# A change to a kernel

A Trainium2 kernel in Tile for eight cores. Each change is traced through the code before it is run; then its result is given, and at the end why.

## The kernel

This version passes the check below. Lines that stand in the diff are not repeated here, as marked.

~~~python
import numpy as np
import concourse.bass as bass
import concourse.tile as tile
from concourse import mybir
BF = mybir.dt.bfloat16
F32 = mybir.dt.float32
AF = mybir.ActivationFunctionType
OP = mybir.AluOpType
AX = mybir.AxisListType
NG, NJ = 5, 3
W = 280
UW = 269
SCALE = 8.0 ** -0.5
LN_SCALE = float(2.0 ** 20)
def input_shard_spec():
    b = ("core_a", "core_b")
    return {"x": (b, "hbm", None), "ctx_2048": (b, None, None), "fside_S_0": ("hbm",)}
def kernel(tc, ins, outs):
    nc = tc.nc
    out = outs[0]
    x, ctx, fs = ins["x"], ins["ctx_2048"], ins["fside_S_0"]
# ... lines 22 to 36 stand in the diff
        maskt = sb.tile([128, 4], F32, name="maskt")
        xt = sb.tile([128, 160], BF, name="xt")
        WQ = sb.tile([80, 2, 160], BF, name="WQ")
        WK = sb.tile([128, 2, 160], BF, name="WK")
        WVI = sb.tile([128, 2, 164], BF, name="WVI")
        WKI = sb.tile([128, 2, 160], BF, name="WKI")
        WVP = sb.tile([128, 2, 160], BF, name="WVP")
        WW = sb.tile([48, 5, 160], BF, name="WW")
# ... lines 45 to 87 stand in the diff
                    for r in range(4):
                        nc.tensor.matmul(q_ps[32 * r:32 * r + 32, g - lo, :], WQ[:, a, 32 * g:32 * g + 32], xT[:, a, :],
                                         start=(a == 0), stop=(a == 1), tile_position=(0, 32 * r), skip_group_check=True)
# ... lines 91 to 97 stand in the diff
        def transposes(s, tps, engs):
            for eh in range(2):
                for c in range(4):
                    nc.tensor.transpose(tps[eh][:, c, :], EC[0][:, 4 * s + c, 8:264].rearrange("p (e a) -> p a e", a=2)[:, eh, :], eye[:])
                engs[eh](ETs[s][:, eh], tps[eh])
        vcopy, acopy = nc.vector.tensor_copy, nc.scalar.copy
        def kproj(s, gs, kp, copy):
            for i, g in enumerate(gs):
                for eh in range(2):
                    for r in range(4):
                        nc.tensor.matmul(kp[32 * r:32 * r + 32, i, :], WK[:, eh, 32 * g:32 * g + 32],
                                         ETs[s][:, eh, r, :], start=(eh == 0), stop=(eh == 1),
                                         tile_position=(0, 32 * r), skip_group_check=True)
            copy(KG[gs[0]][:, s, :], kp[:, 0, :])
# ... lines 112 to 193 stand in the diff
                for eh in range(2):
                    for r in range(4):
# ... lines 196 to 232 stand in the diff
        ipn = sb.tile([128, 4], F32, name="ipn")
        lnb = sb.tile([128, 1], F32, name="lnb")
        nc.gpsimd.memset(lnb[:], float(0.5 * np.log(LN_SCALE)))
        lnh = sb.tile([128, 1], F32, name="lnh")
        nc.gpsimd.memset(lnh[:], float(0.5 * np.log(LN_SCALE) + np.log(0.5)))
        ones = sb.tile([128, 128], BF, name="ones")
        nc.gpsimd.memset(ones[:], 1.0)
        sq = sb.tile([128, 2, 4], BF, name="sq")
        nc.gpsimd.tensor_tensor(sq[:], ETT[:, :, 61:65], ETT[:, :, 61:65], OP.mult)
        def ip_setup():
            b = bank([128, 512], F32, "ips")
            ki = b[0:32, 0:40].rearrange("p (w g n) -> p w g n", w=2, g=5)
            for w, t in ((0, WKI), (1, WVP)):
                for g in range(NG):
                    for eh in range(2):
                        nc.tensor.matmul(ki[:, w, g, :], t[:, eh, 32 * g:32 * g + 32], ETT[:, eh, 61:65],
                                         start=(eh == 0), stop=(eh == 1), skip_group_check=True)
            for eh in range(2):
                nc.tensor.matmul(b[:, 48:52], ones[:], sq[:, eh, :], start=(eh == 0), stop=(eh == 1),
                                 skip_group_check=True)
            for j in range(4):
                nc.vector.tensor_scalar(KB[:, :, :, j, :], ki, maskt[0:32, j:j + 1], None, OP.mult)
            nc.vector.tensor_scalar(ipn[:], b[:, 48:52], 1e-24, None, OP.max)
            nc.scalar.activation(ipn[:], ipn[:], AF.Ln, scale=LN_SCALE)
            nc.scalar.activation(ipn[:], ipn[:], AF.Exp, scale=-0.5, bias=lnb[:])
            sip = b[:, 64:144]
            for g in range(NG):
# ... lines 260 to 331 stand in the diff
                nsq, rz, rz2, f, nm, zi = (st[:, i:i + 1] for i in range(6))
                nc.scalar.activation(junk[:], ub[:, e0:e0 + 256], AF.Square, accum_out=nsq)
                nc.vector.reciprocal(rz, ub[:, zc:zc + 1])
                nc.vector.tensor_scalar(Y[:, g, 8 * j:8 * j + 8], ub[:, vc:vc + 8], rz, None, OP.mult)
                nc.vector.tensor_tensor(rz2, rz, rz, OP.mult)
                nc.vector.tensor_scalar(f, nsq, rz2, 1e-24, OP.mult, OP.max)
                nc.scalar.activation(f, f, AF.Ln, scale=LN_SCALE)
                nc.scalar.activation(f, f, AF.Exp, scale=-0.5, bias=lnh[:])
                nc.vector.tensor_tensor(f, f, rz, OP.mult)
                fu = wk_pool.tile([128, 4], F32, name="ful", tag="ful", bufs=4)
                nc.vector.tensor_tensor(fu[:], ub[:, zc + 1:zc + 5], ipn[:], OP.mult)
                nc.vector.scalar_tensor_tensor(fu[:], fu[:], f, SIP[:, g, j, :], OP.mult, OP.add)
                nc.vector.tensor_reduce(nm, fu[:], AX.X, OP.max, negate=True)
# ... lines 345 to 390 stand in the diff
        nc.tensor.matmul(o_ps, yT[:, NG - 1, :], WW[:, NG - 1, :], start=False, stop=True)
        mine = sb.tile([128, 160], BF, name="mine")
        nc.vector.tensor_tensor(mine[:], o_ps, xb[:], OP.add)
        every = sb.tile([128, 8, 160], BF, name="every")
        with tc.collective(replica_groups=[list(range(8))], shared_outs=[every[:]], sems=1) as cc:
            (recv,) = cc.sems
            cc.remote_dma_broadcast_einops(every[:], mine[:], remote_sem=recv, repeat="R p f -> S p R f")
            cc.wait_inc(recv, 16, acquire=[every[:]])
        nc.sync.dma_start(out=out[:, :, :].rearrange("b (h p) o -> p (b h) o", p=128), in_=every[:])
~~~

## The check

Each version is built for the chip and then run in the instruction-level simulator with its race detector on. The run must end, and the outputs must be finite and agree with the reference within bounds. A version can fail by a data race, a semaphore race, a deadlock, NaN or inf, wrong values, a read of memory that it has not written, or a refusal by the build. The simulator fills memory that was never written with NaN and refuses most reads of bytes that still belong to an earlier tile. Tile gives a tile its slot at its first write; tiles of one tag take their slots in the order in which the code first writes them, while other ready work may be reordered; a deadlock over slots is found when the kernel is built.

## Change 1, to the kernel above

~~~diff
--- before.py
+++ after.py
@@ -22,15 +22,13 @@
     wq, wk, wv = ins["L0_xattn_W_q"], ins["L0_xattn_W_k"], ins["L0_xattn_W_v"]
     wki, wvi = ins["L0_xattn_W_k_ip"], ins["L0_xattn_W_v_ip"]
     wo, bo = ins["L0_xattn_W_out"], ins["L0_xattn_b_out"]
-    cc_ = (np.arange(128) % 32) // 8
-    mask_d = nc.inline_tensor((cc_[:, None] == np.arange(4)[None, :]).astype(np.float32), name="c_mask")
     from contextlib import ExitStack
     with ExitStack() as es:
         sb = es.enter_context(tc.tile_pool(name="sb", bufs=1))
         wk_pool = es.enter_context(tc.tile_pool(name="wkp", bufs=2))
         ps = es.enter_context(tc.tile_pool(name="ps", bufs=1, space=bass.MemoryType.PSUM))
-        def bank(shape, dt=F32, name="bk"):
-            return ps.tile(shape, dt, name=name, tag="u", bufs=4)
+        def bank(shape, dt=F32, name="bk", tag="ub"):
+            return ps.tile(shape, dt, name=name, tag=tag, bufs=2)
         EC = [sb.tile([128, 12, W], BF, name=f"EC{c}") for c in range(4)]
         main = ctx[0, 0:1536, :].rearrange("(p c) e -> p c e", c=12)
         eye = sb.tile([128, 128], BF, name="eye")
@@ -45,43 +43,46 @@
         fsb = sb.tile([128, 1], BF, name="fsb")
         bob = sb.tile([128, 160], BF, name="bob")
         tl = sb.tile([65, 256], BF, name="tl")
-        ET5 = sb.tile([128, 2, 5, W], BF, name="ET5")
+        ET5 = sb.tile([128, 10, W], BF, name="ET5")
         nc.scalar.preload_act_table_set("natural_log_exp_and_others")
         warm = sb.tile([128, 512], BF, name="warm")
         nc.vector.memset(warm[:], 0.0)
         nc.gpsimd.memset(eye[:], 1.0)
         nc.gpsimd.affine_select(eye[:], eye[:], [[-1, 128]], OP.is_equal, 0.0, base=0, channel_multiplier=1)
-        nc.sync.dma_start(out=xt[:], in_=x[0, :, :])
+        m16 = sb.tile([128, 4, 4], F32, name="m16")
+        nc.gpsimd.memset(m16[:], 1.0)
+        nc.gpsimd.affine_select(m16[:], m16[:], [[-8, 4], [-32, 4]], OP.is_ge, 0.0, base=0, channel_multiplier=1)
+        nc.gpsimd.affine_select(m16[:], m16[:], [[8, 4], [32, 4]], OP.is_ge, 0.0, base=7, channel_multiplier=-1)
+        nc.vector.tensor_reduce(maskt[:], m16[:], AX.X, OP.add)
+        nc.sync.dma_start(out=EC[0][:, 0:4, 8:264], in_=main[:, 0:4, :])
+        nc.scalar.dma_start(out=xt[:], in_=x[0, :, :])
+        nc.gpsimd.dma_start(out=tl[:], in_=ctx[0, 1536:1601, :])
         nc.sync.dma_start(out=WQ[:], in_=wq[:, :].rearrange("(p a) c -> p a c", a=2))
-        nc.sync.dma_start(out=EC[0][:, 0:4, 8:264], in_=main[:, 0:4, :])
-        nc.scalar.dma_start(out=maskt[:], in_=mask_d[:, :])
-        nc.sync.dma_start(out=WK[:], in_=wk[:, :].rearrange("(p a) c -> p a c", a=2))
+        nc.scalar.dma_start(out=WK[:], in_=wk[:, :].rearrange("(p a) c -> p a c", a=2))
         nc.sync.dma_start(out=EC[0][:, 4:8, 8:264], in_=main[:, 4:8, :])
-        nc.scalar.dma_start(out=tl[:], in_=ctx[0, 1536:1601, :])
         nc.scalar.dma_start(out=WVI[:, :, 0:160], in_=wv[:, :].rearrange("(p a) c -> p a c", a=2))
         nc.sync.dma_start(out=EC[0][:, 8:12, 8:264], in_=main[:, 8:12, :])
         nc.sync.dma_start(out=EC[1][:, :, 8:264], in_=main[:, :, :])
-        for j in range(4):
-            for hf in range(2):
-                nc.sync.dma_start(out=ET5[32 * j:32 * j + 32, hf, :, 8:264],
-                                  in_=ctx[0, 1536 + 32 * hf:1568 + 32 * hf, :].unsqueeze(1).to_broadcast([32, 5, 256]))
-        nc.gpsimd.dma_start(out=WKI[:], in_=wki[:, :].rearrange("(p a) c -> p a c", a=2))
-        nc.gpsimd.dma_start(out=WVP[:], in_=wvi[:, :].rearrange("(p a) c -> p a c", a=2))
-        nc.gpsimd.dma_start(out=WW[0:32, :, :], in_=wo[:, :].rearrange("(g p) o -> p g o", p=32))
-        nc.gpsimd.dma_start(out=fsb[:], in_=fs[:].rearrange("(p a) -> p a", a=1))
-        nc.gpsimd.dma_start(out=bob[:], in_=bo[:].partition_broadcast(128))
+        for k in range(2):
+            nc.sync.dma_start(out=ET5[64 * k:64 * k + 64, :, 8:264],
+                              in_=ctx[0, 1536:1600, :].unsqueeze(1).to_broadcast([64, 10, 256]))
+        nc.sync.dma_start(out=WKI[:], in_=wki[:, :].rearrange("(p a) c -> p a c", a=2))
+        nc.sync.dma_start(out=WVP[:], in_=wvi[:, :].rearrange("(p a) c -> p a c", a=2))
         nc.sync.dma_start(out=EC[2][:, :, 8:264], in_=main[:, :, :])
         nc.sync.dma_start(out=EC[3][:, :, 8:264], in_=main[:, :, :])
+        nc.sync.dma_start(out=WW[0:32, :, :], in_=wo[:, :].rearrange("(g p) o -> p g o", p=32))
+        nc.sync.dma_start(out=fsb[:], in_=fs[:].rearrange("(p a) -> p a", a=1))
+        nc.sync.dma_start(out=bob[:], in_=bo[:].partition_broadcast(128))
         for c in range(4):
             nc.gpsimd.memset(EC[c][:, :, 264:265], 1.0)
-        nc.gpsimd.memset(ET5[:, :, :, 264:265], 1.0)
-        wps = bank([128, 512], F32, "wps")
-        for _ in range(4):
-            nc.tensor.matmul(wps[:], warm[:, 0:128], warm[:], start=True, stop=True)
-        xT_ps = bank([80, 2, 128], BF, "xT_ps")
+        nc.gpsimd.memset(ET5[:, :, 264:265], 1.0)
+        wps = bank([128, 512], F32, "wps", "ua")
+        def warmup(k, n):
+            for _ in range(k):
+                nc.tensor.matmul(wps[:, 0:n], warm[:, 0:128], warm[:, 0:n], start=True, stop=True)
         xT = sb.tile([80, 2, 128], BF, name="xT")
         QR = sb.tile([128, 5, 128], BF, name="QR")
-        QB = sb.tile([128, 5, 4, 128], BF, name="QB")
+        QB = [sb.tile([128, 4, 128], BF, name=f"QB_{g}") for g in range(NG)]
         def qgroups(lo, hi, q_ps):
             for g in range(lo, hi):
                 for a in range(2):
@@ -91,7 +92,7 @@
             nc.vector.tensor_copy(QR[:, lo:hi, :], q_ps)
         def qmask(g):
             for j in range(4):
-                nc.vector.tensor_scalar(QB[:, g, j, :], QR[:, g, :], maskt[:, j:j + 1], None, OP.mult)
+                nc.vector.tensor_scalar(QB[g][:, j, :], QR[:, g, :], maskt[:, j:j + 1], None, OP.mult)
         ETs = [sb.tile([128, 2, 4, 128], BF, name=f"ET_{s}") for s in range(NJ)]
         KG = [sb.tile([128, NJ, 128], BF, name=f"KG_{g}") for g in range(NG)]
         VT = sb.tile([128, 12, 164], BF, name="VT")
@@ -112,82 +113,48 @@
         def slots(e, c0, c1):
             ap = EC[e][:, c0:c1, :]
             return bass.AP(tensor=ap.tensor, offset=ap.offset, ap=[ap.ap[0], [W, c1 - c0], [UW, 2], [1, 8]])
-        def vproj(c0, copy):
-            vp = bank([128, 3, 164], F32, "vp")
-            for i in range(3):
+        def vproj(c0, tag):
+            vp = bank([128, 2, 164], F32, "vp", tag)
+            for i in range(2):
                 c = c0 + i
                 for eh in range(2):
                     nc.tensor.matmul(vp[:, i, :], ETs[c // 4][:, eh, c % 4, :], WVI[:, eh, :],
                                      start=(eh == 0), stop=(eh == 1))
-            copy(VT[:, c0:c0 + 3, :], vp[:])
-        def fill_v(g, c0=0, c1=12):
-            for pr in range(2):
-                h = 4 * g + 2 * pr
-                nc.gpsimd.tensor_copy(slots(2 * (g % 2) + pr, c0, c1),
-                                      VT[:, c0:c1, 8 * h:8 * h + 16].rearrange("p c (k d) -> p c k d", k=2))
-        def fill_ip(cs, c0=0, c1=12):
-            for c in cs:
-                nc.gpsimd.tensor_copy(EC[c][:, c0:c1, 265:269], VT[:, c0:c1, 160:164])
+            vcopy(VT[:, c0:c0 + 2, :], vp[:])
+        def fill_v(g, pr, c0=0, c1=12):
+            h = 4 * g + 2 * pr
+            nc.gpsimd.tensor_copy(slots(2 * (g % 2) + pr, c0, c1),
+                                  VT[:, c0:c1, 8 * h:8 * h + 16].rearrange("p c (k d) -> p c k d", k=2))
+        def fill_ip(c, c0=0, c1=12):
+            nc.gpsimd.tensor_copy(EC[c][:, c0:c1, 265:269], VT[:, c0:c1, 160:164])
         PT = {}
         def scores(g, s):
             sc = ps.tile([128, 4, 512], F32, name="sc", tag="sc", bufs=1)
             for r in range(4):
                 nc.tensor.matmul(sc[:, r, :], KG[g][32 * r:32 * r + 32, s, :],
-                                 QB[32 * r:32 * r + 32, g].rearrange("p h s -> p (h s)"),
+                                 QB[g][32 * r:32 * r + 32].rearrange("p h s -> p (h s)"),
                                  start=True, stop=True, tile_position=(32 * r, 0))
-            pt = wk_pool.tile([128, 4, 4, 128], BF, name="pt", tag="pt", bufs=5)
+            pt = wk_pool.tile([128, 4, 4, 128], BF, name="pt", tag="pt", bufs=7)
             nc.scalar.activation(pt[:].rearrange("p r h s -> p r (h s)"), sc[:], AF.Exp, scale=SCALE)
             PT[g, s] = pt
         UB = {}
-        def umain(g, s):
-            if s == 0:
-                UB[g] = [bank([128, 512], F32, f"ub{j}") for j in range(4)]
-            for j in range(4):
+        PTT = {}
+        def umain(g, s, heads, stop=False):
+            for j in heads:
+                if s == 0:
+                    UB[g, j] = bank([128, 512], F32, f"ub{j}", "ua" if j < 2 else "ub")
                 e = EC[2 * (g % 2) + j // 2]
                 o = 0 if j % 2 == 0 else 8
                 for c in range(4):
-                    nc.tensor.matmul(UB[g][j][:, 0:UW], PT[g, s][:, c, j, :], e[:, 4 * s + c, o:o + UW],
-                                     start=(s == 0 and c == 0), stop=(s == NJ - 1 and c == 3))
-        def utail(g):
-            for half in range(2):
-                n = 32 if half == 0 else 29
-                for j in range(4):
-                    o = 0 if j % 2 == 0 else 8
-                    nc.tensor.matmul(UB[g][j][:, 0:UW], PTT["t"][32 * j:32 * j + n, half, g, :],
-                                     ET5[32 * j:32 * j + n, half, g, o:o + UW],
-                                     start=False, stop=False, tile_position=(32 * j, 0))
-        def half(n):
-            return bank([128, 4, 128], BF, n)
-        for a in range(2):
-            nc.tensor.transpose(xT_ps[:, a, :], xt[:].rearrange("p (c a) -> p a c", a=2)[:, a, :], eye[:])
-        vcopy(xT[:], xT_ps[:])
-        tp0 = [half("tp0")[:], half("tp0")[:]]
-        qgroups(0, 1, bank([128, 1, 128], F32, "q0")[:])
-        qmask(0)
-        transposes(0, tp0, (vcopy, acopy))
-        kproj(0, [0], bank([128, 1, 128], F32, "kp")[:], vcopy)
-        scores(0, 0)
-        transposes(1, [half("tp1")[:], half("tp1")[:]], (vcopy, acopy))
-        tt = bank([128, 2, 66], BF, "tt")
-        for eh in range(2):
-            nc.tensor.transpose(tt[:, eh, 0:65], tl[:].rearrange("p (e a) -> p a e", a=2)[:, eh, :], eye[0:65, 0:65])
-        ETT = sb.tile([128, 2, 65], BF, name="ETT")
-        nc.vector.tensor_copy(ETT[:], tt[:, :, 0:65])
-        nc.gpsimd.tensor_copy(WVI[:, :, 160:164], ETT[:, :, 61:65])
-        kproj(1, [0], bank([128, 1, 128], F32, "kp")[:], vcopy)
-        scores(0, 1)
-        transposes(2, [half("tp2")[:], half("tp2")[:]], (vcopy, acopy))
-        for c0 in (0, 3):
-            vproj(c0, vcopy)
-            fill_v(0, c0, c0 + 3)
-            fill_ip([0, 1], c0, c0 + 3)
-        kproj(2, [0], bank([128, 1, 128], F32, "kp")[:], vcopy)
-        scores(0, 2)
-        qgroups(1, 5, bank([128, 4, 128], F32, "q_ps")[:])
-        for c0 in (6, 9):
-            vproj(c0, vcopy)
-            fill_v(0, c0, c0 + 3)
-            fill_ip([0, 1], c0, c0 + 3)
+                    nc.tensor.matmul(UB[g, j][:, 0:UW], PT[g, s][:, c, j, :], e[:, 4 * s + c, o:o + UW],
+                                     start=(s == 0 and c == 0), stop=(stop and c == 3))
+        def utail(g, heads, stop=False):
+            for j in heads:
+                o = 0 if j % 2 == 0 else 8
+                k = 64 * (j % 2)
+                u = 2 * g + j // 2
+                nc.tensor.matmul(UB[g, j][:, 0:UW], PTT["t"][k:k + 61, u // 4, u % 4, :], ET5[k:k + 61, u, o:o + UW],
+                                 start=False, stop=stop, tile_position=(k, 0))
         def prep(g):
             kp = bank([128, NJ, 128], F32, "kp3")
             for s in range(NJ):
@@ -196,37 +163,75 @@
                         nc.tensor.matmul(kp[32 * r:32 * r + 32, s, :], WK[:, eh, 32 * g:32 * g + 32],
                                          ETs[s][:, eh, r, :], start=(eh == 0), stop=(eh == 1),
                                          tile_position=(0, 32 * r), skip_group_check=True)
-            nc.vector.tensor_copy(KG[g][:], kp[:])
+            vcopy(KG[g][:], kp[:])
             qmask(g)
-        KTB = sb.tile([64, 5, 4, 32], BF, name="KTB")
-        KTS = sb.tile([64, 5, 32], BF, name="KTS")
-        VTT = sb.tile([128, 2, 164], BF, name="VTT")
-        mis = bank([128, 512], F32, "mis")
-        kt_ps = mis[0:64, 328:488].rearrange("p (g t) -> p g t", g=5)
-        vt_ps = mis[:, 0:328].rearrange("p (h c) -> p h c", h=2)
+        warmup(5, 512)
+        xT_ps = bank([80, 2, 128], BF, "xT_ps", "ua")
+        tp0 = [bank([128, 4, 128], BF, "tp0")[:] for _ in range(2)]
+        transposes(0, tp0, (vcopy, acopy))
+        for a in range(2):
+            nc.tensor.transpose(xT_ps[:, a, :], xt[:].rearrange("p (c a) -> p a c", a=2)[:, a, :], eye[:])
+        vcopy(xT[:], xT_ps[:])
+        qgroups(0, 1, bank([128, 1, 128], F32, "q0", "ua")[:])
+        kproj(0, [0], bank([128, 1, 128], F32, "kp", "ua")[:], acopy)
+        qmask(0)
+        scores(0, 0)
+        tt = bank([128, 2, 66], BF, "tt", "ua")
+        for eh in range(2):
+            nc.tensor.transpose(tt[:, eh, 0:65], tl[:].rearrange("p (e a) -> p a e", a=2)[:, eh, :], eye[0:65, 0:65])
+        ETT = sb.tile([128, 2, 65], BF, name="ETT")
+        vcopy(ETT[:], tt[:, :, 0:65])
+        vcopy(WVI[:, :, 160:164], ETT[:, :, 61:65])
+        tp1 = bank([128, 2, 4, 128], BF, "tp1")
+        transposes(1, [tp1[:, 0], tp1[:, 1]], (vcopy, vcopy))
+        kproj(1, [0], bank([128, 1, 128], F32, "kp", "ub")[:], vcopy)
+        for c0 in (0, 2):
+            vproj(c0, "ua")
+            fill_v(0, 0, c0, c0 + 2)
+            fill_ip(0, c0, c0 + 2)
+        scores(0, 1)
+        tp2 = bank([128, 2, 4, 128], BF, "tp2")
+        transposes(2, [tp2[:, 0], tp2[:, 1]], (vcopy, vcopy))
+        kproj(2, [0], bank([128, 1, 128], F32, "kp", "ub")[:], vcopy)
+        scores(0, 2)
+        umain(0, 0, (0, 1))
+        for c0 in (4, 6):
+            vproj(c0, "ub")
+            fill_v(0, 0, c0, c0 + 2)
+            fill_ip(0, c0, c0 + 2)
+        umain(0, 1, (0, 1))
+        for c0 in (8, 10):
+            vproj(c0, "ub")
+            fill_v(0, 0, c0, c0 + 2)
+            fill_ip(0, c0, c0 + 2)
+        qgroups(1, 5, bank([128, 4, 128], F32, "q_ps")[:])
+        KTS = sb.tile([128, 5, 64], BF, name="KTS")
+        KTB = sb.tile([128, 5, 4, 64], BF, name="KTB")
+        VTT = sb.tile([128, 160], BF, name="VTT")
+        kt_ps = bank([128, 5, 64], F32, "kt_ps")
         for g in range(NG):
             for eh in range(2):
-                for r in range(2):
+                for r in range(4):
                     nc.tensor.matmul(kt_ps[32 * r:32 * r + 32, g, :], WK[:, eh, 32 * g:32 * g + 32],
-                                     ETT[:, eh, 32 * r:32 * r + 32], start=(eh == 0), stop=(eh == 1),
+                                     ETT[:, eh, 0:64], start=(eh == 0), stop=(eh == 1),
                                      tile_position=(0, 32 * r), skip_group_check=True)
-        for hf in range(2):
-            for eh in range(2):
-                for r in range(4):
-                    nc.tensor.matmul(vt_ps[32 * r:32 * r + 32, hf, :], ETT[:, eh, 32 * hf:32 * hf + 32],
-                                     WVI[:, eh, :], start=(eh == 0), stop=(eh == 1),
-                                     tile_position=(0, 32 * r), skip_group_check=True)
-        nc.vector.tensor_copy(KTS[:], kt_ps)
-        nc.vector.tensor_copy(VTT[:], vt_ps)
+        vcopy(KTS[:], kt_ps[:])
         for j in range(4):
-            nc.vector.tensor_scalar(KTB[:, :, j, :], KTS[:], maskt[0:64, j:j + 1], None, OP.mult)
-        nc.gpsimd.tensor_copy(ET5[:, :, :, 265:269], VTT[:, :, 160:164].unsqueeze(2).to_broadcast([128, 2, 5, 4]))
-        for j in range(4):
-            o = 0 if j % 2 == 0 else 269
-            nc.gpsimd.tensor_copy(
-                ET5[32 * j:32 * j + 32, :, :, o:o + 8],
-                VTT[32 * j:32 * j + 32, :, 0:160].rearrange("p h (g q) -> p h g q", g=5)[:, :, :, 8 * j:8 * j + 8])
+            nc.vector.tensor_scalar(KTB[:, :, j, :], KTS[:], maskt[:, j:j + 1], None, OP.mult)
+        fill_v(0, 1)
+        fill_ip(1)
+        umain(0, 2, (0, 1))
         prep(1)
+        vt_ps = bank([128, 164], F32, "vt_ps")
+        for eh in range(2):
+            for k in range(2):
+                nc.tensor.matmul(vt_ps[64 * k:64 * k + 64, :], ETT[:, eh, 0:64], WVI[:, eh, :],
+                                 start=(eh == 0), stop=(eh == 1), tile_position=(0, 64 * k), skip_group_check=True)
+        vcopy(VTT[:], vt_ps[:, 0:160])
+        vcopy(ET5[:, :, 265:269], vt_ps[:, 160:164].unsqueeze(1).to_broadcast([128, 10, 4]))
+        for k in range(2):
+            nc.gpsimd.tensor_copy(ET5[64 * k:64 * k + 64, :, 269 * k:269 * k + 8],
+                                  VTT[64 * k:64 * k + 64, :].rearrange("p (u d) -> p u d", u=10)[:, :, 8 * k:8 * k + 8])
         KB = sb.tile([32, 2, 5, 4, 4], BF, name="KB")
         SIP = sb.tile([128, 5, 4, 4], F32, name="SIP")
         Y = sb.tile([128, 5, 48], BF, name="Y")
@@ -260,72 +265,74 @@
                 nc.tensor.matmul(sip[:, 16 * g:16 * g + 16], QR[0:32, g, :], KB[:, 0, g].rearrange("p j n -> p (j n)"),
                                  start=True, stop=True, skip_group_check=True)
             nc.vector.tensor_scalar(SIP[:].rearrange("p g j n -> p (g j n)"), sip, SCALE, None, OP.mult)
-        PTT = {}
         def tails():
             sc = ps.tile([128, 4, 512], F32, name="sc", tag="sc", bufs=1)
-            for g in range(NG):
-                for r in range(2):
-                    nc.tensor.matmul(sc[:, r + 2 * (g // 4), 128 * (g % 4):128 * (g % 4) + 128],
-                                     KTB[32 * r:32 * r + 32, g].rearrange("p j t -> p (j t)"),
-                                     QR[32 * r:32 * r + 32, g, :],
-                                     start=True, stop=True, tile_position=(32 * r, 0))
-            ptt = sb.tile([128, 2, 5, 128], BF, name="ptt")
-            nc.scalar.activation(ptt[:, :, 0:4, :].rearrange("p h g s -> p h (g s)"), sc[:, 0:2, :], AF.Exp, scale=SCALE)
-            nc.scalar.activation(ptt[:, :, 4, :], sc[:, 2:4, 0:128], AF.Exp, scale=SCALE)
+            for u in range(10):
+                r = u % 4
+                nc.tensor.matmul(sc[:, r, 128 * (u // 4):128 * (u // 4) + 128],
+                                 KTB[32 * r:32 * r + 32, u // 2, 2 * (u % 2):2 * (u % 2) + 2].rearrange("p j t -> p (j t)"),
+                                 QR[32 * r:32 * r + 32, u // 2, :],
+                                 start=True, stop=True, tile_position=(32 * r, 0))
+            ptt = sb.tile([128, 3, 4, 128], BF, name="ptt")
+            nc.scalar.activation(ptt[:, 0:2].rearrange("p a r s -> p r a s"),
+                                 sc[:, :, 0:256].rearrange("p r (a s) -> p r a s", a=2), AF.Exp, scale=SCALE)
+            nc.scalar.activation(ptt[:, 2, 0:2], sc[:, 0:2, 256:384], AF.Exp, scale=SCALE)
             PTT["t"] = ptt
         fsf = sb.tile([128, 1], F32, name="fsf")
         nc.gpsimd.tensor_copy(fsf[:], fsb[:])
         xb = sb.tile([128, 160], F32, name="xb")
         nc.gpsimd.tensor_tensor(xb[:], xt[:], bob[:], OP.add)
         US = {}
-        def ucopy(g):
-            us = US[g] = wk_pool.tile([128, 2, 1064], F32, name="us", tag="us", bufs=2)
-            for j in range(4):
+        def ucopy(g, pr):
+            if pr == 0:
+                US[g] = wk_pool.tile([128, 2, 1064], F32, name="us", tag="us", bufs=2)
+            for j in (2 * pr, 2 * pr + 1):
                 b = (j % 2) * UW
-                nc.vector.tensor_copy(us[:, j // 2, b:b + UW], UB[g][j][:, 0:UW])
-        def finalize(g):
+                vcopy(US[g][:, pr, b:b + UW], UB[g, j][:, 0:UW])
+        def finalize(g, lo=0, hi=2):
+            n = hi - lo
             us = US[g]
             junk = wk_pool.tile([128, 256], F32, name="junk", tag="junk", bufs=2)
-            nsq = wk_pool.tile([128, 2, 2], F32, name="nsq", tag="nsq")
-            for j in range(4):
+            nsq = wk_pool.tile([128, n, 2], F32, name="nsq", tag="nsq")
+            for j in range(2 * lo, 2 * hi):
                 e0 = 8 if j % 2 == 0 else UW
                 ev = us[:, j // 2, e0:e0 + 256]
                 nc.vector.scalar_tensor_tensor(junk[:], ev, 1.0, ev, OP.mult, OP.mult,
-                                               accum_out=nsq[:, j // 2, j % 2:j % 2 + 1])
-            mid = us[:, :, 264:264 + 522].rearrange("p a (b k) -> p a b k", k=261)
+                                               accum_out=nsq[:, j // 2 - lo, j % 2:j % 2 + 1])
+            mid = us[:, lo:hi, 264:264 + 522].rearrange("p a (b k) -> p a b k", k=261)
             zv = mid[:, :, :, 0]
             ipv = mid[:, :, :, 1:5]
-            vv = us[:, :, 0:1060].rearrange("p a (b k) -> p a b k", k=530)[:, :, :, 0:8]
-            rz = wk_pool.tile([128, 2, 2], F32, name="rz", tag="rz")
+            vv = us[:, lo:hi, 0:1060].rearrange("p a (b k) -> p a b k", k=530)[:, :, :, 0:8]
+            rz = wk_pool.tile([128, n, 2], F32, name="rz", tag="rz")
             nc.vector.reciprocal(rz[:], zv)
-            n2 = wk_pool.tile([128, 2, 2], F32, name="n2", tag="n2")
+            n2 = wk_pool.tile([128, n, 2], F32, name="n2", tag="n2")
             nc.vector.tensor_tensor(n2[:], nsq[:], rz[:], OP.mult)
             nc.vector.tensor_tensor(n2[:], n2[:], rz[:], OP.mult)
             nc.vector.tensor_scalar(n2[:], n2[:], 1e-24, None, OP.max)
-            lf = wk_pool.tile([128, 2, 2], F32, name="lf", tag="lf")
+            lf = wk_pool.tile([128, n, 2], F32, name="lf", tag="lf")
             nc.scalar.activation(lf[:], n2[:], AF.Ln, scale=LN_SCALE)
             nc.scalar.activation(lf[:], lf[:], AF.Exp, scale=-0.5, bias=lnh[:])
-            nc.vector.tensor_tensor(Y[:, g, 0:32].rearrange("p (a b d) -> p a b d", a=2, b=2), vv,
-                                    rz[:].unsqueeze(3).to_broadcast([128, 2, 2, 8]), OP.mult)
+            nc.vector.tensor_tensor(Y[:, g, 16 * lo:16 * hi].rearrange("p (a b d) -> p a b d", a=n, b=2), vv,
+                                    rz[:].unsqueeze(3).to_broadcast([128, n, 2, 8]), OP.mult)
             nc.vector.tensor_tensor(lf[:], lf[:], rz[:], OP.mult)
-            fu = wk_pool.tile([128, 4, 4], F32, name="fu", tag="fu")
-            f4 = fu[:].rearrange("p (a b) n -> p a b n", a=2)
-            nc.vector.tensor_tensor(f4, ipv, lf[:].unsqueeze(3).to_broadcast([128, 2, 2, 4]), OP.mult)
-            nc.vector.tensor_tensor(fu[:], fu[:], ipn[:].unsqueeze(1).to_broadcast([128, 4, 4]), OP.mult)
-            nc.vector.tensor_tensor(fu[:], fu[:], SIP[:, g], OP.add)
-            mx = wk_pool.tile([128, 4], F32, name="mx", tag="mx")
+            fu = wk_pool.tile([128, 2 * n, 4], F32, name="fu", tag="fu")
+            f4 = fu[:].rearrange("p (a b) n -> p a b n", a=n)
+            nc.vector.tensor_tensor(f4, ipv, lf[:].unsqueeze(3).to_broadcast([128, n, 2, 4]), OP.mult)
+            nc.vector.tensor_tensor(fu[:], fu[:], ipn[:].unsqueeze(1).to_broadcast([128, 2 * n, 4]), OP.mult)
+            nc.vector.tensor_tensor(fu[:], fu[:], SIP[:, g, 2 * lo:2 * hi], OP.add)
+            mx = wk_pool.tile([128, 2 * n], F32, name="mx", tag="mx")
             nc.vector.tensor_reduce(mx[:], fu[:], AX.X, OP.max)
-            nc.vector.tensor_tensor(fu[:], fu[:], mx[:].unsqueeze(2).to_broadcast([128, 4, 4]), OP.subtract)
+            nc.vector.tensor_tensor(fu[:], fu[:], mx[:].unsqueeze(2).to_broadcast([128, 2 * n, 4]), OP.subtract)
             nc.scalar.activation(fu[:], fu[:], AF.Exp)
-            zi = wk_pool.tile([128, 4], F32, name="zi", tag="zi")
+            zi = wk_pool.tile([128, 2 * n], F32, name="zi", tag="zi")
             nc.vector.tensor_reduce(zi[:], fu[:], AX.X, OP.add)
             nc.vector.reciprocal(zi[:], zi[:])
             nc.vector.tensor_scalar(zi[:], zi[:], fsf[:], None, OP.mult)
-            nc.vector.tensor_tensor(Y[:, g, 32:48].rearrange("p (h n) -> p h n", h=4), fu[:],
-                                    zi[:].unsqueeze(2).to_broadcast([128, 4, 4]), OP.mult)
-        def finalize_last(g):
-            for j in range(4):
-                ub = UB[g][j]
+            nc.vector.tensor_tensor(Y[:, g, 32 + 8 * lo:32 + 8 * hi].rearrange("p (h n) -> p h n", h=2 * n), fu[:],
+                                    zi[:].unsqueeze(2).to_broadcast([128, 2 * n, 4]), OP.mult)
+        def finalize_last(g, heads):
+            for j in heads:
+                ub = UB[g, j]
                 e0, zc, vc = (8, 264, 0) if j % 2 == 0 else (0, 256, 261)
                 junk = wk_pool.tile([128, 256], F32, name="junkl", tag="junkl")
                 st = wk_pool.tile([128, 8], F32, name="st", tag="st", bufs=4)
@@ -345,46 +352,69 @@
                 nc.scalar.activation(fu[:], fu[:], AF.Exp, bias=nm, accum_out=zi)
                 nc.vector.reciprocal(zi, zi)
                 nc.vector.tensor_scalar(Y[:, g, 32 + 4 * j:36 + 4 * j], fu[:], zi, fsf[:], OP.mult, OP.mult)
-        order = [(g, s) for g in range(NG) for s in range(NJ)]
-        AHEAD = 3
-        for i, (g, s) in enumerate(order):
-            if i > 0 and i + AHEAD - 1 < len(order):
-                scores(*order[i + AHEAD - 1])
-            if s == 0 and g > 0:
-                if g + 1 < NG:
+        tails()
+        scores(1, 0)
+        umain(0, 0, (2, 3))
+        umain(0, 1, (2, 3))
+        scores(1, 1)
+        umain(0, 2, (2, 3))
+        utail(0, (0, 1), True)
+        ucopy(0, 0)
+        utail(0, (2, 3), True)
+        ucopy(0, 1)
+        for e in (2, 3):
+            fill_ip(e)
+            fill_v(1, e - 2)
+        fill_v(2, 0)
+        fill_v(2, 1)
+        scores(1, 2)
+        PAIRMAJOR = [(0, 0), (0, 1), (0, 2), (1, 0), (1, 1), (1, 2)]
+        MIXED = [(0, 0), (0, 1), (1, 0), (1, 1), (0, 2), (1, 2)]
+        for g in range(1, NG):
+            last = g == NG - 1
+            for k, (pr, s) in enumerate(PAIRMAJOR if g > 2 else MIXED):
+                hs = (2 * pr, 2 * pr + 1)
+                if last and pr == 1:
+                    break
+                if k == 1 and not last:
                     prep(g + 1)
-                if g == 1:
+                if k == 1 and g == 1:
                     ip_setup()
-                finalize(g - 1)
-            if i == 1:
-                tails()
-                fill_ip([2, 3])
-                fill_v(1)
-            if s == NJ - 1:
-                utail(g)
-            umain(g, s)
-            if s == NJ - 1:
-                if g < NG - 1:
-                    ucopy(g)
+                if k % 2 == 1 and not last:
+                    scores(g + 1, k // 2)
+                if s == 2:
+                    utail(g, hs)
+                umain(g, s, hs, s == 2)
+                if k == 1:
+                    finalize(g - 1)
+                if s == 2:
+                    ucopy(g, pr)
                     if g + 2 < NG:
-                        fill_v(g + 2)
-                else:
-                    fin = ps.tile([128, 4, 512], F32, name="fin", tag="sc", bufs=1)
-                    yT_ps = fin[0:48, 0, 0:320].bitcast(BF).rearrange("p (g s) -> p g s", g=5)
-                    yT = sb.tile([48, 5, 128], BF, name="yT")
-                    o_ps = fin[:, 1, 0:160]
-                    for lo, hi, bk in ((0, 3, 2), (3, 5, 3)):
-                        vw = fin[32:48, bk, 0:160 * (hi - lo)].rearrange("p (g o) -> p g o", o=160)
-                        for q in range(lo, hi):
-                            nc.tensor.matmul(vw[:, q - lo, :], KB[:, 1, q].rearrange("p j n -> p (j n)"), WW[0:32, q, :],
-                                             start=True, stop=True, tile_position=(0, 32))
-                        nc.vector.tensor_copy(WW[32:48, lo:hi, :], vw)
-                    for q in range(NG - 1):
-                        nc.tensor.transpose(yT_ps[:, q, :], Y[:, q, :], eye[:])
-                    nc.vector.tensor_copy(yT[:, 0:4], yT_ps[:, 0:4])
-                    for q in range(NG - 1):
-                        nc.tensor.matmul(o_ps, yT[:, q, :], WW[:, q, :], start=(q == 0), stop=False)
-                    finalize_last(g)
+                        fill_v(g + 2, pr)
+            if last:
+                for j in (2, 3):
+                    umain(g, 0, (j,))
+                    if j == 2:
+                        finalize(g, 0, 1)
+                        fin = ps.tile([128, 4, 512], F32, name="fin", tag="sc", bufs=1)
+                        yT_ps = fin[0:48, 0, 0:320].bitcast(BF).rearrange("p (g s) -> p g s", g=5)
+                        yT = sb.tile([48, 5, 128], BF, name="yT")
+                        o_ps = fin[:, 1, 0:160]
+                        for lo, hi, bk in ((0, 3, 2), (3, 5, 3)):
+                            vw = fin[32:48, bk, 0:160 * (hi - lo)].rearrange("p (g o) -> p g o", o=160)
+                            for q in range(lo, hi):
+                                nc.tensor.matmul(vw[:, q - lo, :], KB[:, 1, q].rearrange("p j n -> p (j n)"), WW[0:32, q, :],
+                                                 start=True, stop=True, tile_position=(0, 32))
+                            vcopy(WW[32:48, lo:hi, :], vw)
+                        for q in range(NG - 1):
+                            nc.tensor.transpose(yT_ps[:, q, :], Y[:, q, :], eye[:])
+                        vcopy(yT[:, 0:4], yT_ps[:, 0:4])
+                        for q in range(NG - 1):
+                            nc.tensor.matmul(o_ps, yT[:, q, :], WW[:, q, :], start=(q == 0), stop=False)
+                    umain(g, 1, (j,))
+                    utail(g, (j,))
+                    umain(g, 2, (j,), True)
+                    finalize_last(g, (j,))
         yT2 = fin[0:48, 2, 0:64].bitcast(BF)
         nc.tensor.transpose(yT2, Y[:, NG - 1, :], eye[:])
         nc.vector.tensor_copy(yT[:, NG - 1, :], yT2)
~~~

### Trace

Step 1, the hunks in order.
- Header: `mask_d` goes. `bank` gains a `tag`, default "ub", `bufs=2`.
- ET5 becomes [128, 10, W]. `m16` builds `maskt` on GpSimd and VectorE. DMAs change order and queue; ET5 loads with two DMAs. `wps` takes tag "ua". QB becomes five tiles.
- `vproj` does 2 chunks, `fill_v` takes one pair, `fill_ip` one EC tile. pt has 7 buffers. `umain` and `utail` take heads, and UB is keyed (g, j) with tags "ua" or "ub".
- Prologue rewritten. KTS, KTB, VTT, `kt_ps` and `vt_ps` reshaped.
- `tails` handles 10 units u, with ptt [128, 3, 4, 128]. `ucopy` and `finalize` take pairs, `finalize_last` takes heads.
- The main loop becomes a (pair, s) list, with a split last group.

Step 2, PSUM size. "ua" 2 banks, "ub" 2 banks and sc 4x512 fp32 = 4 banks make 8. The largest new tile is `tp1`, 2x4x128 bf16 = 2048 B, one bank. `kt_ps` is 5x64x4 = 1280 B, `vp` 2x164x4 = 1312 B. All fit.

Step 3, the mask. First select keeps p - 8j - 32q >= 0; the second keeps 7 - p + 8j + 32q >= 0. Together p lies in 8j+32q .. 8j+32q+7. The reduce over X sums q, so maskt[p, j] = 1 exactly when (p % 32)//8 == j. Checks: p = 0 gives j = 0; p = 45 gives 45-32 = 13, j = 1; p = 127 gives j = 3. This equals the removed `cc_` table. Output and input are fp32.

Step 4, DMA queues. Do the moves of WKI, WVP, WW, fsb and bob from GpSimd to SP drop a cast? The Trainium skill's DMA page allows casts only from GpSimd. WQ and WK already travel on SP into bf16 tiles, and fsb and bob are bf16 tiles converted later by `tensor_copy` and `tensor_tensor`, which suggests bf16 sources. The input dtypes are not printed; this is the one open residue.

Step 5, tag "ua" in code order. wps (warmup), xT_ps, q0, kp, tt, vp, vp, UB[0,0], UB[0,1]. Each early tile is copied out before a third is needed. From UB[0,0] until `ucopy(0, 0)`, does another "ua" tile appear? The later `vproj` calls pass "ub" and the rest default to "ub". Next come UB[1,0] and UB[1,1], after that copy.

Step 6, tag "ub". tp0, tp0, tp1, kp, tp2, kp, four vp, q_ps, kt_ps, kp3, vt_ps: each is drained before the next but one. Then `umain(0, 0, (2, 3))` takes both slots until `ucopy(0, 1)`, with only `scores` taking a PSUM tile between, which uses "sc". In g = 1, k = 1, `prep(2)` and `ip_setup` take kp3 and ips; UB[1,2] and UB[1,3] start at k = 2. For g = 3, PAIRMAJOR, `prep(4)` is at k = 1 and UB[3,2] at k = 3. At g = 4 there is no prep, and UB[4,2] and UB[4,3] start in turn. No third live tile arises, so the code order itself is a deadlock-free schedule.

Step 7, pt with 7 slots. Before the loop (0,0..2) and (1,0..2) are at most 6. In MIXED at k = 5, (g,0..2) and (g+1,0..2) are live, 6. us has 2: US[2]'s readers, `finalize(2)`, come at g = 3, k = 1, before US[4]. sc has 1: every scores tile ends with its exp, and `fin` comes after scores(4,2).

Step 8, prologue data. vproj(0) and vproj(2) read ETs[0], 4 and 6 read ETs[1], 8 and 10 read ETs[2], each after its transposes. WVI columns 160:164 are written by `vcopy(WVI[:, :, 160:164], ...)` before the first vproj. umain(0,0,(0,1)) reads EC[0] chunks 0..3, whose slots and ip columns are filled for c0 = 0, 2, and whose column 264 is memset. Chunks 4..7 and 8..11 follow likewise. EC[1] is filled by `fill_v(0, 1)` and `fill_ip(1)` before heads 2 and 3.

tp1 and tp2 hold both halves in one bank: can VectorE read half 0 while TensorE writes half 1? Tile orders two engines within a bank of one tensor, and transposes accumulate nothing.

Step 9, tails. u = 5: r = 1, columns 128:256, KTB[32:64, 2, 2:4], so output partition 64jj + t is head 2+jj of group 2. `utail(2, j=3)`: u = 5, k = 64, ptt[64:125, 1, 1]. The first exp maps sc[:, r, a] to ptt[:, a, r], thus u = 4a + r: matches. u = 9: r = 1, columns 256:384, second exp writes ptt[:, 2, 1], read as u//4 = 2, u%4 = 1. Unwritten sc[:, 2:4, 256:] is not read. Row tile r always writes bank r, so no two row tiles share a bank.

Step 10, ET5. The text tail is 61 rows, ip rows 61..64. ET5[64:125, u, 8:277] for odd heads needs 8:264 (DMA), 264 (memset), 265:269 (`vcopy` from vt_ps) and 269:277 (gpsimd copy with k = 1). Even heads read 0:269 on partitions 0..60: slot 0:8 comes from k = 0. V columns are 16u + 8k = 8(2u + k), head 4g + j. A 61-row contraction at partition 64 sits in tile row 64, and `tile_position=(k, 0)` agrees. Each UB bank sees one fixed tail position.

vt_ps: both 64-row outputs are written with start at eh = 0, each clearing only its own quadrants by the Trainium skill's PSUM page. kt_ps completes each g before the next start. Both are sound.

Step 11, accumulation. UB[0,j]: start at s = 0, c = 0; three umain calls; `utail(..., True)`. UB[g,j]: s 0, 1, tail, s 2 with stop. For g = 4, j = 2, the same by hand. Every UB owns its bank, so no start clears another.

Step 12, refills. `fill_v(2, 0/1)` rewrites EC[0] and EC[1] after all group 0 reads. `fill_v(g + 2, pr)` follows group g's last read of EC[2(g%2)+pr]; g = 2 fills 4. EC[2] and EC[3] get ip and group 1 before g = 1.

Step 13, finalize. finalize(4, 0, 1): n = 1, mid columns 264 and 525 = 269+256 are the sums; vv at 0 and 530 = 269+261. Y 0:16 and 32:40. finalize_last covers j = 2, 3: Y 16:32 and 40:48. All 48 columns are covered before `yT2`. `fin` reads Y groups 0..3, the last written by finalize(3) at g = 4, k = 1. SIP and ipn come from `ip_setup` before finalize(0).

Step 14, SBUF. pt grows 8 KiB, the other changes about 2 KiB; EC 26.9 KB, pt 28.7 KB and us 17 KB leave wide room.

Step 15, weighing. No fault emerged. The riskiest new access is the tail read `ET5[k:k + 61, u, o:o + UW]` with k = 64, closed by the copy to `269 * k:269 * k + 8` and the vt_ps broadcast. The remaining doubt lies in the unseen input dtypes and the builder's view of 61-row tiles. The forecast is a pass.

Verdict before the run: it passes the check (chance of passing: 85 in 100).

### Result

The version passed the check.

## Why change 1 passed

A near version read memory that it had not written, or went out of bounds:

~~~text
concourse.bass_interp.WorkerFailure: Worker process crashed during simulation: 1 (exit code 1), 2 (exit code 1), 3 (exit code 1), 4 (exit code 1), 5 (exit code 1), 6 (exit code 1), 7 (exit code 1), 8 (exit code 1)
Worker 1 raised RuntimeError: Attempt to read data for sbuf tensor ipn_485 (id: 51) accessed memory that's uninitialized
(The other workers' errors are in this exception's `raised`, and on stderr.)
~~~

From that version to this one:

~~~diff
--- before.py
+++ after.py
@@ -379,5 +379,5 @@
                 if k == 1 and not last:
                     prep(g + 1)
-                if k == 2 and g == 1:
+                if k == 1 and g == 1:
                     ip_setup()
                 if k % 2 == 1 and not last:
~~~

The order inside one trip of the new loop could most easily have broken. `finalize(g - 1)` runs at `k == 1`. For g = 1 it reads `ipn[:].unsqueeze(1)` and `SIP[:, g, 2 * lo:2 * hi]`. Both tiles get their first values only inside `ip_setup()`: `nc.vector.tensor_scalar(ipn[:], b[:, 48:52], 1e-24, None, OP.max)`, then Ln and Exp, and last the write of SIP. In this version `if k == 1 and g == 1:` calls it in the same trip, above `finalize(0)`, so the writes are traced first and Tile orders the reads behind them.

The near version differs only in `if k == 2 and g == 1:`. There `finalize(0)` is traced one trip earlier than the writer. Its reads then have no earlier write to wait for, and the message names `ipn_485` as uninitialized. It names no instruction, but the multiplication in `finalize(0)` is the only reader of `ipn` traced before that `ip_setup()`.

The deciding rule comes from the code's order together with the message: a dependency follows the traced order, and a writer placed later cannot feed an earlier read.

On a chip. No chip run of this version is shown, and a pass in the simulator leaves that open.

The trace in hindsight. The forecast was right. Step 13 decided it: "SIP and ipn come from `ip_setup` before finalize(0)", though it did not quote the `k == 1` guard and step 15 ranked the ET5 read as riskier. Step 5, "Each early tile is copied out", is false: `wps` is never read or copied. Step 7, in MIXED at k = 5 "(g,0..2) and (g+1,0..2) are live, 6", is false: (g,0) and (g,1) are last read at k = 2 and k = 3, so 4 are live. Neither slip affects the outcome. Step 4 rested on unprinted input dtypes; the pass settles that the build accepts the SP loads, and the 61-row tails as well, for the checker only.

To carry over. When a setup call and its consumer both sit under trip conditions of a rewritten loop, list for each tile the setup fills the trip and line of its first write and of its first read, and check that the write comes first in code order.
